# A change to a kernel

A Trainium2 kernel in raw Bass. Each change is traced through the code before it is run; then its result is given, and at the end why.

## The inputs

From the reference program:

~~~python
kernel_name = 'mk_conv_attn_hybrid_d2_conv_nchw128_r4_524494'
~~~

The reference program's inputs, by name, type and shape:

~~~text
x: float32 [8, 32, 16, 16]
L0_conv_w_off: float32 [18, 32, 3, 3]
L0_conv_b_off: float32 [18]
L0_conv_w_dcn: float32 [32, 32, 3, 3]
L1_attn_v_matrix: float32 [4, 8, 1, 32, 32]
L1_attn_q_matrix: float32 [4, 8, 1, 32, 32]
L1_ffn_gate_w: float32 [16, 32]
L1_ffn_gate_b: float32 [16]
L1_ffn_weight1: float32 [16, 33, 128]
L1_ffn_weight2: float32 [16, 129, 32]
~~~

## The kernel

This version passes the check below. Parts that the changes do not touch are left out, as marked.

~~~python
from contextlib import ExitStack
import numpy as np
import concourse.bass as bass
from concourse import mybir
F32 = mybir.dt.float32
ACT = mybir.ActivationFunctionType
ALU = mybir.AluOpType
AX = mybir.AxisListType
B, C, H, W = 8, 32, 16, 16
T = H * W
TAPS, KS = 9, 3
LAYERS, HEADS = 4, 8
E, HID, TOPK = 16, 128, 8
EPS = 1e-5
P = 128
GB = P // C
G = B // GB
HALVES = T // P
HR = H // HALVES
BR = 2
BP = BR * W
QB = HR // BR
WR = 4
WP = WR * W
OC = 2 * TAPS
PAIRS = GB
PN = G * PAIRS
CHUNKS = H - 2 * WR + 1
D = WR + W
HB = 4
RING = 3
def first_row(j, ky):
    return min(max(BR * j - 2 + ky, 0), H - WR)
def constants():
    p = np.arange(P)
    img, ch = p // C, p % C
    t = {}
    t["identity"] = np.eye(P)
    t["same_image"] = (img[:, None] == img[None, :])
    r, col = p // W, p % W
    k = np.arange(TAPS)
    x = col[:, None] + (k % KS - 1)[None]
    t["dx_base"] = x[:, :, None] - np.arange(W)
    y = r[:, None, None] + HR * np.arange(HALVES)[None, :, None] + (k // KS - 1)[None, None]
    low = np.array([[[first_row((HR * h + i) // BR, q // KS) for q in k] for h in range(HALVES)] for i in r])
    t["dy_base"] = (y - low)[..., None] - np.arange(WR)
    t["dy_all"] = y[:, 0, :, None] - np.arange(H)
    t["ones"] = np.ones((P, 1))
    t["first_identity"] = (p[:, None] == ch[None, :])
    t["center"] = (img[:, None] == img[None, :]) * ((ch[:, None] == ch[None, :]) - 1.0 / C)
    t["spread"] = (ch[:, None] == ch[None, :])
    t["image_expert"] = np.tile(img[:, None] == np.arange(GB), (1, E))
    t["quarter_expert"] = (img[:, None] == np.arange(E) % GB)
    t["own_image"] = (p % B)[:, None] == np.arange(B)
    t["expert_columns"] = np.zeros((P, P))
    t["expert_columns"][:E] = np.arange(E)[:, None] == (p // B)[None]
    return {n: np.ascontiguousarray(a.reshape(P, -1).astype(np.float32)) for n, a in t.items()}
FIRST = ("identity", "dx_base", "dy_base")
def build(nc, ap):
    consts = constants()
    first_w = sum(consts[n].shape[1] for n in FIRST)
    all_w = sum(a.shape[1] for a in consts.values())
    with ExitStack() as ctx:
        def sb(name, shape):
            return ctx.enter_context(nc.sbuf_tensor(name, shape, F32))
        def sem(name):
            return ctx.enter_context(nc.semaphore(name))
        table = sb("table", [P, all_w])
        at = {}
# ... lines 70 to 73 left out
        ident = at["identity"]
        same_image3 = at["same_image"].rearrange("p (b c) -> p b c", b=GB)
        x_in = [sb(f"x_in{g}", [P, T]) for g in range(G)]
        w_off = sb("w_off", [P, TAPS, GB * OC])
        b_off = sb("b_off", [GB * OC, 1])
        w_c = sb("w_c", [KS * C, KS, C])
        q_t = sb("q_t", [P, LAYERS, HEADS * C])
        v_d = sb("v_d", [P, LAYERS, HEADS, P])
# ... lines 82 to 90 left out
        gn_mv = sb("gn_mv", [P, G, 2])
        gn_r = sb("gn_r", [P, G, 6])
        gn_pad = [sb(f"gn_pad{g}", [P, H + 2, W + 2]) for g in range(G)]
        gn_x = [sb(f"gn_x{g}", [P, T]) for g in range(G)]
        off_s = sb("off_s", [GB * OC, G * HALVES, P])
        gn_t = [sb(f"gn_t{g}", [P, CHUNKS, P]) for g in range(G)]
        off_t = [sb(f"off_t{g}", [P, HALVES, GB * OC]) for g in range(G)]
        near_max = sb("near_max", [P, G])
        near_n = sb("near_n", [P, 1])
        is_far = ctx.enter_context(nc.sbuf_tensor("is_far", [1, 1], mybir.dt.int32))
# ... lines 101 to 103 left out
        samp = [sb(f"samp{g}", [KS * C, GB, KS, T]) for g in range(G)]
# ... lines 105 to 130 left out
        hid_d = sb("hid_d", [P, 4, 4 * 5 * B])
        ex_d = sb("ex_d", [P, B, C])
        y = [sb(f"y{g}", [P, T]) for g in range(G)]
        bank = [ctx.enter_context(nc.psum_tensor(f"bank{i}", [P, 512], F32)) for i in range(8)]
        ring = bank[:RING]
        smp_ps = bank[3:6]
        conv_ps = bank[6]
        off_cs = [bank[3], bank[4], bank[3], bank[4]]
        off_ps = [bank[5], bank[6], bank[7], bank[6]]
        tok_ps = [bank[7], bank[6]]
        chain_ps = [bank[1], bank[4]]
        ch_ps = [bank[2], bank[3]]
# ... lines 143 to 146 left out
        warm_ps = bank[7]
        s = {n: sem(n) for n in (
            "x0_in", "x1_in", "tab0_in", "tab1_in", "woff_in", "wk_in", "q_in", "vd_in", "ffn_in",
            "warm_set", "hid_set", "eps_set", "pad_set", "gn_var", "gn_std", "pad_done", "flat_done", "off_mm", "off_copy", "off_tr",
            "off_done", "dist", "abs", "hat", "near_max", "near_n", "near_mm", "near_done", "prod", "ring_mm", "evac",
            "smp_mm", "smp0_done", "smp1_done", "co_mm", "x1_done",
            "lg_mm", "top_done", "prob_done", "route_done", "rt_mm", "rt_done",
            "pl_mm", "pl_done", "sp_mm", "sp_done", "hid_mm", "hid_done", "ex_mm", "ex_done",
            "y_mm", "y0_done", "y1_done", "out_done", "vector_op", "act_table")}
# ... lines 156 to 158 left out
                  "move_mm", "move_done", "next_mm", "att_mm", "x2_done"):
            s[n] = [sem(f"{n}{g}") for g in range(G)]
        block = ctx.enter_context(nc.Block())
        BEFORE_WINDOWS = 2
        LEAD = 2
        def ring_use(n):
            return KS * (n + 1) + (KS if n >= BEFORE_WINDOWS else 0)
        WINDOW_USE = (0, KS * (BEFORE_WINDOWS + 1))
        @block.sync
        def _(sp):
            sp.dma_start(x_in[0][:], ap["x"][0]).then_inc(s["x0_in"], 16)
            sp.dma_start(table[:, :first_w], ap["table"][:, :first_w]).then_inc(s["tab0_in"], 16)
            sp.dma_start(b_off[:], ap["b_off"]).then_inc(s["woff_in"], 16)
            sp.dma_start(x_in[1][:], ap["x"][1]).then_inc(s["x1_in"], 16)
            sp.dma_start(table[:, first_w:], ap["table"][:, first_w:]).then_inc(s["tab1_in"], 16)
# ... lines 174 to 185 left out
        FFN_IN = 16 * 6
        @block.gpsimd
        def _(pool):
            pool.memset(warm[:], 0.0).then_inc(s["warm_set"], 1)
            pool.memset(eps[:], EPS).then_inc(s["eps_set"], 1)
            for g in range(G):
                pool.memset(gn_pad[g][:], 0.0).then_inc(s["pad_set"], 1)
            pool.memset(hid_d[:], 0.0).then_inc(s["hid_set"], 1)
        @block.vector
        def _(dve):
            own = {"sem": s["vector_op"], "n": 0}
            def link(ins):
                own["n"] += 1
                ins.then_inc(own["sem"], 1)
                dve.wait_ge(own["sem"], own["n"])
            def issue(ins):
                own["n"] += 1
                ins.then_inc(own["sem"], 1)
                return own["n"]
            def inverse_root(v, q, root_done, n, root, tmp, r, final):
                link(dve.reciprocal(q, v))
                dve.wait_ge(root_done, n)
                squared = issue(dve.scalar_tensor_tensor(out=tmp, in0=root, scalar=-0.5, in1=root, op0=ALU.mult,
                                                         op1=ALU.mult))
                issue(dve.tensor_tensor(r, root, q, ALU.mult))
                dve.wait_ge(own["sem"], squared)
                link(dve.tensor_tensor(tmp, tmp, q, ALU.mult))
                link(dve.scalar_tensor_tensor(out=final, in0=tmp, scalar=1.5, in1=r, op0=ALU.add, op1=ALU.mult))
            def group_norm(g):
                dve.wait_ge(s["x0_in"] if g == 0 else s["x1_in"], 16)
                link(dve.bn_stats(gn_stats[:, g, :], x_in[g][:]))
                r = gn_r
                dve.bn_aggr(gn_mv[:, g, :], gn_stats[:, g, :]).then_inc(s["gn_var"], 1)
                dve.wait_ge(s["gn_var"], g + 1)
                link(dve.tensor_scalar(r[:, g, 0:1], gn_mv[:, g, 1:2], EPS, None, ALU.add))
                inverse_root(r[:, g, 0:1], r[:, g, 2:3], s["gn_std"], g + 1, r[:, g, 1:2], r[:, g, 3:4], r[:, g, 5:6],
                             r[:, g, 4:5])
                dve.wait_ge(s["pad_set"], g + 1)
                dve.tensor_scalar(gn_pad[g][:, 1:H + 1, 1:W + 1], x_in[g][:].rearrange("p (h w) -> p h w", h=H),
                                  gn_mv[:, g, 0:1], r[:, g, 4:5], ALU.subtract, ALU.mult).then_inc(s["pad_done"], 1)
            def distance(g, h, off):
                o = off.rearrange("p (u a) -> p u a", a=2)
                d = hat[g][:, h].rearrange("p (b k) q -> p b k q", b=GB)
                for a, part, base in ((1, slice(WR, D), at["dx_base"]),
                                      (0, slice(0, WR), at["dy_base"][:, h * TAPS * WR:(h + 1) * TAPS * WR])):
                    n = part.stop - part.start
                    dve.tensor_tensor(
                        d[:, :, :, part],
                        base.rearrange("p (k q) -> p k q", k=TAPS).unsqueeze(1).broadcast_to([P, GB, TAPS, n]),
                        o[:, :, a].rearrange("p (b k) -> p b k", b=GB).unsqueeze(3).broadcast_to([P, GB, TAPS, n]),
                        ALU.add).then_inc(s["dist"], 1)
            def hat_values(g, h):
                if g == 0:
                    dve.wait_ge(s["abs"], h + 1)
                else:
                    dve.wait_ge(s["dist"], 2 * (HALVES + h + 1))
                    link(dve.scalar_tensor_tensor(out=hat[g][:, h], in0=hat[g][:, h], scalar=-1.0, in1=hat[g][:, h],
                                                  op0=ALU.mult, op1=ALU.max))
                dve.tensor_scalar(hat[g][:, h], hat[g][:, h], 1.0, 1.0, ALU.min, ALU.subtract).then_inc(s["hat"], 1)
            def largest(g):
                dve.wait_ge(s["off_done"], HALVES * (g + 1))
                dve.tensor_reduce(near_max[:, g:g + 1],
                                  off_t[g][:].rearrange("p h (u a) -> p (h u) a", a=2)[:, :, 0], AX.X, ALU.max,
                                  apply_absolute_value=True).then_inc(s["near_max"], 1)
            def count_near():
                dve.wait_ge(s["near_max"], G)
                dve.tensor_scalar(near_max[:], near_max[:], 1.0, 0.0, ALU.is_le, ALU.add,
                                  accum_out=near_n[:]).then_inc(s["near_n"], 1)
            def decide():
                dve.wait_ge(s["near_mm"], 1)
                dve.tensor_scalar(is_far[:], bank[7][0:1, 0:1], float(G * P), None,
                                  ALU.is_lt).then_inc(s["near_done"], 1)
            def product(n, h):
                g, b = divmod(n, PAIRS)
                if n >= HB:
                    dve.wait_ge(s["ring_mm"], ring_use(n - HB) + KS)
                dve.wait_ge(s["hat"], g * HALVES + h + 1)
                v = hat[g][:, h, b * TAPS:(b + 1) * TAPS, :]
                dve.tensor_tensor(hats[:, n % HB, :, h * WP:(h + 1) * WP].rearrange("p k (r q) -> p k r q", r=WR),
                                  v[:, :, 0:WR].unsqueeze(3).broadcast_to([P, TAPS, WR, W]),
                                  v[:, :, WR:D].unsqueeze(2).broadcast_to([P, TAPS, WR, W]),
                                  ALU.mult).then_inc(s["prod"], 1)
            def sampled(n):
                g, b = divmod(n, PAIRS)
                dve.wait_ge(s["smp_mm"], n + 1)
                dve.tensor_copy(samp[g][:, b, :, P:2 * P],
                                smp_ps[(2 * n + 1) % 3][0:KS * C, 0:KS * P].rearrange("p (k t) -> p k t", k=KS)
                                ).then_inc(s["smp1_done"], 1)
            def x1_sum(g, q):
                dve.wait_ge(q["co_mm"], g + 1)
                dve.tensor_tensor(x1[g][:], conv_ps[:, 0:T], x_in[g][:], ALU.add).then_inc(q["x1_done"], 1)
            def far_hats(g, h):
                o = off_t[g][:, h].rearrange("p (u a) -> p u a", a=2)[:, :, 0]
# ... lines 279 to 296 left out
            def far_convolve(g):
                for h in range(HALVES):
                    if g or h:
                        dve.wait_ge(far["prod"], (g * HALVES + h) * GB * KS)
                    far_hats(g, h)
                    for b in range(GB):
                        for ky in range(KS):
                            far_product(g, h, b, ky)
                x1_sum(g, far)
            seg = lambda a: a.rearrange("p (s c) -> p s c", c=C)
            def ln_variance(n, g):
                st = lambda k: ln_s[:, n, k, g, :]
                dve.wait_ge(s["ln_sq"][g], n + 1)
                dve.tensor_reduce(st(1), seg(ln_sq[g][:]), AX.X, ALU.add).then_inc(s["ln_var"][g], 1)
            def ln_scale(n, g):
                st = lambda k: ln_s[:, n, k, g, :]
                dve.wait_ge(s["ln_var"][g], n + 1)
                link(dve.tensor_scalar(st(2), st(1), 1.0 / C, EPS, ALU.mult, ALU.add))
                inverse_root(st(2), st(4), s["ln_std"][g], n + 1, st(3), st(5), st(0), st(6))
                dve.tensor_tensor(seg(z_t[n][g][:].rearrange("p h q -> p (h q)")), seg(tok_ps[g][:, 0:T]),
                                  st(6).unsqueeze(2).broadcast_to([P, 2 * GB, C]), ALU.mult).then_inc(s["zt_done"][g], 1)
            def gram_start(g):
                dve.wait_ge(s["gram_mm"][g], 1)
                dve.tensor_tensor(gram[g][:], tok_ps[g][:, 0:P], at["same_image"], ALU.mult).then_inc(s["gram_done"][g], 1)
            def chain_part(l, g):
                dve.wait_ge(s["part_mm"][g], l + 1)
                dve.scalar_tensor_tensor(out=part[g][:], in0=chain_ps[g][:, 0:P], scalar=1.0 / (T * HEADS),
                                         in1=at["first_identity"], op0=ALU.mult, op1=ALU.add).then_inc(s["part_done"][g], 1)
            def chain_step(l, g):
                dve.wait_ge(s["step_mm"][g], l + 1)
                dve.tensor_tensor(step[g][:], chain_ps[g][:, P:2 * P], at["same_image"],
                                  ALU.mult).then_inc(s["step_done"][g], 1)
            def chain_gram(l, g):
                dve.wait_ge(s["ga_mm"][g], l + 1)
                dve.tensor_tensor(ga[g][:], rep_ps[g][:, P:2 * P], at["same_image"],
                                  ALU.mult).then_inc(s["ga_done"][g], 1)
            def chain_next(l, g):
                dve.wait_ge(s["next_mm"][g], l + 1)
                dve.tensor_copy(gram[g][:], chain_ps[g][:, 2 * P:3 * P]).then_inc(s["gram_done"][g], 1)
            def x2_sum(g):
                dve.wait_ge(s["att_mm"][g], 1)
                dve.tensor_tensor(x2[g][:], ch_ps[g][:, 0:T], x1[g][:], ALU.add).then_inc(s["x2_done"][g], 1)
            def experts():
# ... lines 340 to 357 left out
                dve.tensor_tensor(pool_e[:].rearrange("p e (g b) -> p g e b", g=G),
                                  bank[5][:, 0:P].rearrange("p (g n) -> p g n", g=G)
                                  .rearrange("p g (e b) -> p g e b", e=E),
                                  at["quarter_expert"].unsqueeze(1).unsqueeze(3).broadcast_to([P, G, E, GB]),
                                  ALU.mult).then_inc(s["sp_done"], 1)
                dve.wait_ge(s["ex_mm"], 1)
                for g in range(G):
                    b = slice(g * GB, (g + 1) * GB)
                    dve.tensor_tensor(ex_d[:, b], bank[7][:, 0:C].unsqueeze(1).broadcast_to([P, GB, C]),
                                      at["own_image"][:, b].unsqueeze(2).broadcast_to([P, GB, C]),
                                      ALU.mult).then_inc(s["ex_done"], 1)
                dve.wait_ge(s["y_mm"], 1)
                dve.tensor_copy(y[0][:], ch_ps[0][:, 0:T]).then_inc(s["y0_done"], 1)
            for g in range(G):
                group_norm(g)
            dve.wait_ge(s["tab0_in"], 16)
            for h in range(HALVES):
                dve.wait_ge(s["off_tr"], h + 1)
                distance(0, h, off_ps[h][:, 0:GB * OC])
            for h in range(HALVES):
                hat_values(0, h)
                product(0, h)
            for n in range(1, PAIRS):
                for h in range(HALVES):
                    product(n, h)
            for h in range(HALVES):
                dve.wait_ge(s["off_tr"], HALVES + h + 1)
                distance(1, h, off_ps[HALVES + h][:, 0:GB * OC])
            for h in range(HALVES):
                hat_values(1, h)
            for g in range(G):
                largest(g)
            count_near()
            for n in range(HB, PN):
                sampled(n - HB)
                for h in range(HALVES):
                    product(n, h)
                if n == PN - 2:
                    decide()
            dve.wait_ge(s["near_done"], 1)
            far_flag = dve.value_load(is_far[0:1, 0:1], min_val=0, max_val=1)
            x1_sum(0, s)
# ... lines 400 to 454 left out
        def _(act):
            act.dma_start(w_off[:], ap["w_off"]).then_inc(s["woff_in"], 16)
            act.wait_ge(s["eps_set"], 1)
            act.activation(prob[:, 0:1], eps[:, 0:1], ACT.Sqrt).then_inc(s["act_table"], 1)
            def group_norm(g):
                act.wait_ge(s["gn_var"], g + 1)
                act.activation(gn_r[:, g, 1:2], gn_mv[:, g, 1:2], ACT.Sqrt, bias=eps[:, 0:1]).then_inc(s["gn_std"], 1)
            def flat(g):
                act.wait_ge(s["pad_done"], g + 1)
                act.copy(gn_x[g][:].rearrange("p (h w) -> p h w", h=H),
                         gn_pad[g][:, 1:H + 1, 1:W + 1]).then_inc(s["flat_done"], 1)
            def offsets(i):
                act.wait_ge(s["off_mm"], i + 1)
                if i == 0:
                    act.wait_ge(s["woff_in"], 32)
                act.activation(off_s[:, i, :], off_cs[i][0:GB * OC, 0:P], ACT.Identity,
                               bias=b_off[:, 0:1]).then_inc(s["off_copy"], 1)
            def magnitude(g, h):
                i = g * HALVES + h
                act.wait_ge(s["dist"], 2 * (i + 1))
                act.activation(hat[g][:, h], hat[g][:, h], ACT.Abs).then_inc(s["abs"], 1)
            def keep_offsets(g, h):
                i = g * HALVES + h
                act.wait_ge(s["dist"], 2 * (i + 1))
                act.copy(off_t[g][:, h], off_ps[i][:, 0:GB * OC]).then_inc(s["off_done"], 1)
            def windows(g):
                for i in range(KS):
                    act.wait_ge(s["ring_mm"], WINDOW_USE[g] + i + 1)
                    act.copy(gn_t[g][:, KS * i:KS * (i + 1)].rearrange("p w q -> p (w q)"),
                             ring[i][:, 0:KS * P]).then_inc(s["evac"], 1)
            def weights(n):
                if n >= 2:
                    act.wait_ge(s["smp_mm"], n - 1)
                for i in range(KS):
                    act.wait_ge(s["ring_mm"], ring_use(n) + i + 1)
                    act.copy(wts[:, n % 2, i * KS * P:(i + 1) * KS * P], ring[i][:, 0:KS * P]).then_inc(s["evac"], 1)
            def sampled(n):
                g, b = divmod(n, PAIRS)
                act.wait_ge(s["smp_mm"], n + 1)
                act.copy(samp[g][:, b, :, 0:P],
                         smp_ps[2 * n % 3][0:KS * C, 0:KS * P].rearrange("p (k t) -> p k t", k=KS)
                         ).then_inc(s["smp0_done"], 1)
            def far_convolve(g):
                act.wait_ge(s["x1_done"], g + 1)
                for h in range(HALVES):
                    for b in range(GB):
                        u = (g * HALVES + h) * GB + b
                        for ky in range(KS):
                            n = u * KS + ky
                            act.wait_ge(far["ring_mm"], n + 1)
                            for i in range(2):
                                act.copy(far_wts[:, i, :], ring[i][:, 0:KS * P]).then_inc(far["evac"], 1)
                        act.wait_ge(far["smp_mm"], u + 1)
                        act.copy(samp[g][:, b, :, h * P:(h + 1) * P],
                                 smp_ps[0][0:KS * C, 0:KS * P].rearrange("p (k t) -> p k t", k=KS)
                                 ).then_inc(far["smp_done"], 1)
            def ln_square(n, g):
                act.wait_ge(s["ln_mm"][g], n + 1)
                act.activation(ln_sq[g][:], tok_ps[g][:, 0:T], ACT.Square).then_inc(s["ln_sq"][g], 1)
            def ln_root(n, g):
                act.wait_ge(s["ln_var"][g], n + 1)
                act.activation(ln_s[:, n, 3, g, :], ln_s[:, n, 1, g, :], ACT.Sqrt, bias=eps[:, 0:1],
                               scale=1.0 / C).then_inc(s["ln_std"][g], 1)
            def z_copy(n, g):
                act.wait_ge(s["z_tr"][g], n + 1)
                act.copy(z[n][g][:], (ch_ps, tok_ps)[n][g][:, 0:T]).then_inc(s["z_done"][g], 1)
            def chain_heads(l, g):
                act.wait_ge(s["qg_mm"][g], l + 1)
                act.copy(qg[g][:], tok_ps[g][:, 0:HEADS * C]).then_inc(s["qg_done"][g], 1)
            def chain_repeat(l, g):
                act.wait_ge(s["rep_mm"][g], l + 1)
                act.copy(gram_r[g][:], rep_ps[g][:, 0:P]).then_inc(s["rep_done"][g], 1)
            def chain_next(l, g):
                act.wait_ge(s["next_mm"][g], l + 1)
                act.copy(gram[g][:], chain_ps[g][:, 2 * P:3 * P]).then_inc(s["gram_done"][g], 1)
            def chain_move(l, g):
                act.wait_ge(s["move_mm"][g], l + 1)
                act.copy(z[0][g][:], ch_ps[g][:, 0:T]).then_inc(s["move_done"][g], 1)
            for g in range(G):
                group_norm(g)
            flat(0)
            offsets(0)
            flat(1)
            offsets(1)
            magnitude(0, 0)
            magnitude(0, 1)
            windows(0)
            keep_offsets(0, 0)
            keep_offsets(0, 1)
            offsets(2)
            offsets(3)
            weights(0)
            weights(1)
            sampled(0)
            windows(1)
            keep_offsets(1, 0)
            weights(2)
            keep_offsets(1, 1)
            for n in range(1, PAIRS):
                sampled(n)
                weights(n + 2)
            act.wait_ge(s["near_done"], 1)
            far_flag = act.value_load(is_far[0:1, 0:1], min_val=0, max_val=1)
            act.br_ne(far_flag, 0, on_true="act_far0", on_false="act_near0")
# ... lines 559 to 629 left out
        def _(pe):
            def keep_busy(n):
                pe.wait_ge(s["warm_set"], 1)
                for _ in range(n):
                    pe.matmul(warm_ps[:, 0:T], warm[:, 0:P], warm[:], start=True, stop=True)
            def fill(n, out):
                for _ in range(n):
                    pe.matmul(out[:, 0:P], warm[:, 0:P], warm[:, 0:P], start=True, stop=True)
            def offsets(i, taps):
                g, h = divmod(i, HALVES)
                if taps.start == 0:
                    pe.wait_ge(s["pad_done"], g + 1)
                    if i == 0:
                        pe.wait_ge(s["woff_in"], 32)
                    if i >= 2:
                        pe.wait_ge(s["off_copy"], i - 1)
                for k in taps:
                    dy, dx = divmod(k, KS)
                    mm = pe.matmul(off_cs[i][0:GB * OC, 0:P].rearrange("p (r q) -> p r q", r=HR), w_off[:, k, :],
                                   gn_pad[g][:, h * HR + dy:h * HR + dy + HR, dx:dx + W],
                                   start=(k == 0), stop=(k == TAPS - 1))
                if taps.stop == TAPS:
                    mm.then_inc(s["off_mm"], 1)
            def offset_back(i):
                pe.wait_ge(s["off_copy"], i + 1)
                if i == G * HALVES - 1:
                    pe.wait_ge(s["off_done"], HALVES)
                pe.transpose(off_ps[i][:, 0:GB * OC], off_s[:, i, :],
                             ident[0:GB * OC, 0:GB * OC]).then_inc(s["off_tr"], 1)
            def ring_free(use):
                if use >= RING:
                    pe.wait_ge(s["evac"], use - RING + 1)
            def windows(g, parts):
                pe.wait_ge(s["flat_done"], g + 1)
                for i in parts:
                    ring_free(WINDOW_USE[g] + i)
                    for k in range(KS):
                        r = i * KS + k
                        mm = pe.transpose(ring[i][:, k * P:(k + 1) * P], gn_x[g][:, r * W:(r + 2 * WR) * W], ident)
                    mm.then_inc(s["ring_mm"], 1)
            def transposes(n):
                pe.wait_ge(s["prod"], HALVES * (n + 1))
                for ky in range(KS):
                    ring_free(ring_use(n) + ky)
                    for kx in range(KS):
                        mm = pe.transpose(ring[ky][:, kx * P:(kx + 1) * P], hats[:, n % HB, ky * KS + kx, :], ident)
                    mm.then_inc(s["ring_mm"], 1)
            def sample(n):
                g, b = divmod(n, PAIRS)
                if n == 1:
                    pe.wait_ge(s["off_done"], 1)
                if n:
                    pe.wait_ge(s["smp0_done"], n)
                    if n > 1:
                        pe.wait_ge(s["smp1_done"], n - 1)
                w = wts[:, n % 2, :].rearrange("q (y k m) -> q y k m", y=KS, k=KS)
                pe.wait_ge(s["evac"], ring_use(n) + KS)
                if n == PAIRS:
                    pe.wait_ge(s["evac"], WINDOW_USE[1] + KS)
                for j in range(QB):
                    cols = slice(j * BP, (j + 1) * BP)
                    for ky in range(KS):
                        for h in range(HALVES):
                            rows = slice(h * WP, (h + 1) * WP)
                            chunk = first_row(h * QB + j, ky) - h * WR
                            mm = pe.matmul(
                                smp_ps[(2 * n + h) % 3][ky * C:(ky + 1) * C, 0:KS * P]
                                .rearrange("p (k t) -> p k t", k=KS)[:, :, cols],
                                gn_t[g][rows, chunk, b * C:(b + 1) * C], w[rows, ky, :, cols], start=True, stop=True,
                                tile_position=(h * WP, ky * C))
                mm.then_inc(s["smp_mm"], 1)
            def contract(g, q):
                if q is far:
                    pe.wait_ge(far["smp_done"], GB * HALVES * (g + 1))
                else:
                    pe.wait_ge(s["smp0_done"], PAIRS * (g + 1))
                    pe.wait_ge(s["smp1_done"], PAIRS * (g + 1))
                    if g == 0:
                        pe.wait_ge(s["wk_in"], 16)
                if g:
                    pe.wait_ge(q["x1_done"], g)
                for k in range(KS):
                    for b in range(GB):
                        mm = pe.matmul(conv_ps[b * C:(b + 1) * C, 0:T], w_c[:, k, :], samp[g][:, b, k, :],
                                       start=(k == 0), stop=(k == KS - 1), tile_position=(0, b * C))
                mm.then_inc(q["co_mm"], 1)
            def count_near():
                pe.wait_ge(s["tab1_in"], 16)
                pe.wait_ge(s["near_n"], 1)
                pe.matmul(bank[7][0:1, 0:1], near_n[:], at["ones"], start=True, stop=True).then_inc(s["near_mm"], 1)
            def far_convolve(g):
                pe.wait_ge(s["x1_done"], g + 1)
                if g == 0:
                    pe.wait_ge(s["evac"], ring_use(PAIRS + 1) + KS)
                else:
                    pe.wait_ge(s["rep_done"][0], 1)
                    pe.wait_ge(s["part_done"][0], 1)
                    pe.wait_ge(s["z_done"][0], 1)
                flat = far_prod[:].rearrange("p k (i m) -> p k i m", i=2)
                for h in range(HALVES):
                    for b in range(GB):
                        u = (g * HALVES + h) * GB + b
                        for ky in range(KS):
                            n = u * KS + ky
                            pe.wait_ge(far["prod"], n + 1)
                            if n:
                                pe.wait_ge(far["evac"], 2 * n)
                            for i in range(2):
                                for kx in range(KS):
                                    mm = pe.transpose(ring[i][:, kx * P:(kx + 1) * P], flat[:, kx, i, :], ident)
                            mm.then_inc(far["ring_mm"], 1)
                            if ky == 0 and u:
                                pe.wait_ge(far["smp_done"], u)
                            pe.wait_ge(far["evac"], 2 * (n + 1))
                            for i in range(2):
                                mm = pe.matmul(smp_ps[0][ky * C:(ky + 1) * C, 0:KS * P],
                                               gn_t[g][:, i * (CHUNKS - 1), b * C:(b + 1) * C], far_wts[:, i, :],
                                               start=(i == 0), stop=(i == 1), tile_position=(0, ky * C))
                        mm.then_inc(far["smp_mm"], 1)
                contract(g, far)
                pe.wait_ge(far["x1_done"], g + 1)
# ... lines 751 to 760 left out
            def gram_start(g):
                pe.wait_ge(s["zt_done"][g], 1)
                for h in range(2):
                    mm = pe.matmul(tok_ps[g][:, 0:P], z_t[0][g][:, h, :], z_t[0][g][:, h, :], start=(h == 0), stop=(h == 1))
                mm.then_inc(s["gram_mm"][g], 1)
            def z_back(n, g):
                pe.wait_ge(s["zt_done"][g], n + 1)
                for h in range(2):
                    mm = pe.transpose((ch_ps, tok_ps)[n][g][:, h * P:(h + 1) * P], z_t[n][g][:, h, :], ident)
                mm.then_inc(s["z_tr"][g], 1)
            def chain_heads(l, g):
                pe.wait_ge(s["gram_done"][g], l + 1)
                pe.matmul(tok_ps[g][:, 0:HEADS * C], gram[g][:], q_t[:, l, :], start=True, stop=True).then_inc(s["qg_mm"][g], 1)
# ... lines 774 to 784 left out
            def chain_step(l, g):
                pe.wait_ge(s["part_done"][g], l + 1)
                pe.matmul(chain_ps[g][:, P:2 * P], at["spread"], part[g][:], start=True, stop=True).then_inc(s["step_mm"][g], 1)
            def chain_repeat(l, g):
                pe.matmul(rep_ps[g][:, 0:P], at["spread"], gram[g][:], start=True, stop=True).then_inc(s["rep_mm"][g], 1)
            def chain_gram(l, g):
                pe.wait_ge(s["rep_done"][g], l + 1)
                pe.matmul(rep_ps[g][:, P:2 * P], gram_r[g][:], part[g][:], start=True,
                          stop=True).then_inc(s["ga_mm"][g], 1)
# ... lines 794 to 803 left out
            def chain_next(l, g):
                pe.wait_ge(s["step_done"][g], l + 1)
                pe.wait_ge(s["ga_done"][g], l + 1)
                pe.matmul(chain_ps[g][:, 2 * P:3 * P], step[g][:], ga[g][:], start=True, stop=True).then_inc(s["next_mm"][g], 1)
            def attend(g):
                pe.wait_ge(s["step_done"][g], LAYERS)
                pe.wait_ge(s["move_done"][g], LAYERS - 1)
                pe.matmul(ch_ps[g][:, 0:T], step[g][:], z[0][g][:], start=True, stop=True).then_inc(s["att_mm"][g], 1)
            def gate_bias(m):
                if m == 0:
                    pe.wait_ge(s["ffn_in"], FFN_IN)
                pe.matmul(logit_ps[m][:, 0:T], at["expert_columns"][0:E, :], gate_b[:], start=True, stop=False)
            def gate_start(m):
                pe.wait_ge(s["z_done"][0], 2)
                pe.matmul(logit_ps[m][:, 0:T], gate_w[:, 0, :], z[1][0][:], start=False, stop=False)
            def keep_sum(g):
                pe.wait_ge(s["x2_done"][g], 1)
                pe.matmul(ch_ps[g][:, 0:T], ident, x2[g][:], start=True, stop=False)
            def experts():
# ... lines 823 to 854 left out
                for e in range(4):
                    for q in range(4):
                        mm = pe.matmul(bank[7][q * 4 * B:(q + 1) * 4 * B, 0:C], hid_d[:, q, e * 4 * B:(e + 1) * 4 * B],
                                       w2[:, 4 * q + e, :], start=False, stop=(e == 3),
                                       tile_position=(0, q * 4 * B), skip_group_check=True)
                mm.then_inc(s["ex_mm"], 1)
                fill(2, bank[0])
                for g in range(G):
                    pe.wait_ge(s["ex_done"], g + 1)
                    pe.matmul(ch_ps[g][:, 0:T], ex_d[:, g * GB:(g + 1) * GB, :].rearrange("p b o -> p (b o)"), route[:],
                              start=False, stop=True).then_inc(s["y_mm"], 1)
            keep_busy(7)
            offsets(0, range(0, TAPS))
            offsets(1, range(0, KS))
            pe.wait_ge(s["tab0_in"], 16)
            offset_back(0)
            offsets(1, range(KS, TAPS))
            windows(0, range(0, 1))
            offset_back(1)
            windows(0, range(1, KS))
            offsets(2, range(0, TAPS))
            offsets(3, range(0, KS))
            offset_back(2)
            offsets(3, range(KS, TAPS))
            def unit(n):
                transposes(n)
                if n == 0:
                    offset_back(3)
                if n == PAIRS:
                    count_near()
            unit(0)
            unit(1)
            sample(0)
            windows(1, range(KS))
            for n in range(BEFORE_WINDOWS, PAIRS + 1):
                unit(n)
                sample(n - 1)
            unit(PAIRS + 1)
            contract(0, s)
            pe.wait_ge(s["near_done"], 1)
            far_flag = pe.value_load(is_far[0:1, 0:1], min_val=0, max_val=1)
# ... lines 896 to 981 left out
def kernel(x, L0_conv_w_off, L0_conv_b_off, L0_conv_w_dcn, L1_attn_v_matrix, L1_attn_q_matrix,
# ... lines 983 to 988 left out
    a = {"table": np.concatenate([consts[n] for n in names], axis=1)}
    a["x"] = np.asarray(x).reshape(G, P, T)
    wo = np.asarray(L0_conv_w_off).reshape(OC, C, TAPS).transpose(1, 2, 0)
    w = np.zeros((GB, C, TAPS, GB, OC), f)
    for b in range(GB):
        w[b, :, :, b] = wo
    a["w_off"] = w.reshape(P, TAPS, GB * OC)
    a["b_off"] = np.tile(np.asarray(L0_conv_b_off), GB)[:, None]
    a["w_c"] = np.ascontiguousarray(np.asarray(L0_conv_w_dcn).transpose(2, 1, 3, 0)).reshape(KS * C, KS, C)
    q = np.asarray(L1_attn_q_matrix)[:, :, 0].transpose(3, 0, 1, 2).reshape(C, LAYERS, HEADS * C)
    a["q_t"] = np.tile(q, (GB, 1, 1))
# ... lines 1000 to 1016 left out
    ap = {n: nc.dram_tensor("in_" + n, v.shape, F32, kind="ExternalInput").ap() for n, v in a.items()}
    ap["out"] = nc.dram_tensor("out", (G, P, T), F32, kind="ExternalOutput").ap()
# ... lines 1019 to 1022 left out
~~~

## The check

Each version is built for the chip and then run in the instruction-level simulator with its race detector on. The run must end, and the outputs must be finite and agree with the reference within bounds. A version can fail by a data race, a semaphore race, a deadlock, NaN or inf, wrong values, a read of memory that it has not written, or a refusal by the build. The simulator fills memory that was never written with NaN and refuses most reads of bytes that still belong to an earlier tile.

## Change 1, to the kernel above

~~~diff
--- before.py
+++ after.py
@@ -46,6 +46,7 @@
     t["dy_base"] = (y - low)[..., None] - np.arange(WR)
     t["dy_all"] = y[:, 0, :, None] - np.arange(H)
     t["ones"] = np.ones((P, 1))
+    t["fold"] = (ch[:, None] == np.arange(OC)[None, :])
     t["first_identity"] = (p[:, None] == ch[None, :])
     t["center"] = (img[:, None] == img[None, :]) * ((ch[:, None] == ch[None, :]) - 1.0 / C)
     t["spread"] = (ch[:, None] == ch[None, :])
@@ -55,7 +56,7 @@
     t["expert_columns"] = np.zeros((P, P))
     t["expert_columns"][:E] = np.arange(E)[:, None] == (p // B)[None]
     return {n: np.ascontiguousarray(a.reshape(P, -1).astype(np.float32)) for n, a in t.items()}
-FIRST = ("identity", "dx_base", "dy_base")
+FIRST = ("identity", "fold", "dx_base", "dy_base")
 def build(nc, ap):
     consts = constants()
     first_w = sum(consts[n].shape[1] for n in FIRST)
@@ -74,8 +75,8 @@
         ident = at["identity"]
         same_image3 = at["same_image"].rearrange("p (b c) -> p b c", b=GB)
         x_in = [sb(f"x_in{g}", [P, T]) for g in range(G)]
-        w_off = sb("w_off", [P, TAPS, GB * OC])
-        b_off = sb("b_off", [GB * OC, 1])
+        w_off = sb("w_off", [P, TAPS, C])
+        b_off = sb("b_off", [P, 1])
         w_c = sb("w_c", [KS * C, KS, C])
         q_t = sb("q_t", [P, LAYERS, HEADS * C])
         v_d = sb("v_d", [P, LAYERS, HEADS, P])
@@ -92,7 +93,7 @@
         gn_r = sb("gn_r", [P, G, 6])
         gn_pad = [sb(f"gn_pad{g}", [P, H + 2, W + 2]) for g in range(G)]
         gn_x = [sb(f"gn_x{g}", [P, T]) for g in range(G)]
-        off_s = sb("off_s", [GB * OC, G * HALVES, P])
+        off_s = [sb(f"off_s{g}", [P, GB, T]) for g in range(G)]
         gn_t = [sb(f"gn_t{g}", [P, CHUNKS, P]) for g in range(G)]
         off_t = [sb(f"off_t{g}", [P, HALVES, GB * OC]) for g in range(G)]
         near_max = sb("near_max", [P, G])
@@ -135,7 +136,7 @@
         ring = bank[:RING]
         smp_ps = bank[3:6]
         conv_ps = bank[6]
-        off_cs = [bank[3], bank[4], bank[3], bank[4]]
+        off_cs = bank[3:5]
         off_ps = [bank[5], bank[6], bank[7], bank[6]]
         tok_ps = [bank[7], bank[6]]
         chain_ps = [bank[1], bank[4]]
@@ -147,9 +148,9 @@
         warm_ps = bank[7]
         s = {n: sem(n) for n in (
             "x0_in", "x1_in", "tab0_in", "tab1_in", "woff_in", "wk_in", "q_in", "vd_in", "ffn_in",
-            "warm_set", "hid_set", "eps_set", "pad_set", "gn_var", "gn_std", "pad_done", "flat_done", "off_mm", "off_copy", "off_tr",
+            "warm_set", "hid_set", "eps_set", "pad_set", "gn_var", "gn_std", "pad_done", "flat_done", "flat1_done", "off_mm", "off_copy", "off_tr",
             "off_done", "dist", "abs", "hat", "near_max", "near_n", "near_mm", "near_done", "prod", "ring_mm", "evac",
-            "smp_mm", "smp0_done", "smp1_done", "co_mm", "x1_done",
+            "smp_mm", "smp0_done", "smp1_done", "smp1_second", "co_mm", "x1_done",
             "lg_mm", "top_done", "prob_done", "route_done", "rt_mm", "rt_done",
             "pl_mm", "pl_done", "sp_mm", "sp_done", "hid_mm", "hid_done", "ex_mm", "ex_done",
             "y_mm", "y0_done", "y1_done", "out_done", "vector_op", "act_table")}
@@ -159,7 +160,7 @@
                   "move_mm", "move_done", "next_mm", "att_mm", "x2_done"):
             s[n] = [sem(f"{n}{g}") for g in range(G)]
         block = ctx.enter_context(nc.Block())
-        BEFORE_WINDOWS = 2
+        BEFORE_WINDOWS = 0
         LEAD = 2
         def ring_use(n):
             return KS * (n + 1) + (KS if n >= BEFORE_WINDOWS else 0)
@@ -223,6 +224,9 @@
                 dve.wait_ge(s["pad_set"], g + 1)
                 dve.tensor_scalar(gn_pad[g][:, 1:H + 1, 1:W + 1], x_in[g][:].rearrange("p (h w) -> p h w", h=H),
                                   gn_mv[:, g, 0:1], r[:, g, 4:5], ALU.subtract, ALU.mult).then_inc(s["pad_done"], 1)
+            def flat():
+                dve.tensor_scalar(gn_x[1][:], x_in[1][:], gn_mv[:, 1, 0:1], gn_r[:, 1, 4:5], ALU.subtract,
+                                  ALU.mult).then_inc(s["flat1_done"], 1)
             def distance(g, h, off):
                 o = off.rearrange("p (u a) -> p u a", a=2)
                 d = hat[g][:, h].rearrange("p (b k) q -> p b k q", b=GB)
@@ -270,7 +274,7 @@
                 dve.wait_ge(s["smp_mm"], n + 1)
                 dve.tensor_copy(samp[g][:, b, :, P:2 * P],
                                 smp_ps[(2 * n + 1) % 3][0:KS * C, 0:KS * P].rearrange("p (k t) -> p k t", k=KS)
-                                ).then_inc(s["smp1_done"], 1)
+                                ).then_inc(s["smp1_second"], 1)
             def x1_sum(g, q):
                 dve.wait_ge(q["co_mm"], g + 1)
                 dve.tensor_tensor(x1[g][:], conv_ps[:, 0:T], x_in[g][:], ALU.add).then_inc(q["x1_done"], 1)
@@ -368,8 +372,12 @@
                                       ALU.mult).then_inc(s["ex_done"], 1)
                 dve.wait_ge(s["y_mm"], 1)
                 dve.tensor_copy(y[0][:], ch_ps[0][:, 0:T]).then_inc(s["y0_done"], 1)
+            def both_halves(n):
+                for h in range(HALVES):
+                    product(n, h)
             for g in range(G):
                 group_norm(g)
+            flat()
             dve.wait_ge(s["tab0_in"], 16)
             for h in range(HALVES):
                 dve.wait_ge(s["off_tr"], h + 1)
@@ -377,23 +385,22 @@
             for h in range(HALVES):
                 hat_values(0, h)
                 product(0, h)
-            for n in range(1, PAIRS):
-                for h in range(HALVES):
-                    product(n, h)
+            both_halves(1)
             for h in range(HALVES):
                 dve.wait_ge(s["off_tr"], HALVES + h + 1)
                 distance(1, h, off_ps[HALVES + h][:, 0:GB * OC])
-            for h in range(HALVES):
-                hat_values(1, h)
+            both_halves(2)
+            hat_values(1, 0)
+            both_halves(3)
+            hat_values(1, 1)
+            both_halves(4)
+            both_halves(5)
             for g in range(G):
                 largest(g)
             count_near()
-            for n in range(HB, PN):
-                sampled(n - HB)
-                for h in range(HALVES):
-                    product(n, h)
-                if n == PN - 2:
-                    decide()
+            both_halves(6)
+            decide()
+            both_halves(7)
             dve.wait_ge(s["near_done"], 1)
             far_flag = dve.value_load(is_far[0:1, 0:1], min_val=0, max_val=1)
             x1_sum(0, s)
@@ -459,16 +466,19 @@
             def group_norm(g):
                 act.wait_ge(s["gn_var"], g + 1)
                 act.activation(gn_r[:, g, 1:2], gn_mv[:, g, 1:2], ACT.Sqrt, bias=eps[:, 0:1]).then_inc(s["gn_std"], 1)
-            def flat(g):
-                act.wait_ge(s["pad_done"], g + 1)
-                act.copy(gn_x[g][:].rearrange("p (h w) -> p h w", h=H),
-                         gn_pad[g][:, 1:H + 1, 1:W + 1]).then_inc(s["flat_done"], 1)
-            def offsets(i):
-                act.wait_ge(s["off_mm"], i + 1)
-                if i == 0:
+            def flat():
+                act.wait_ge(s["pad_done"], 1)
+                act.copy(gn_x[0][:].rearrange("p (h w) -> p h w", h=H),
+                         gn_pad[0][:, 1:H + 1, 1:W + 1]).then_inc(s["flat_done"], 1)
+            def offsets(g):
+                act.wait_ge(s["off_mm"], g + 1)
+                if g == 0:
                     act.wait_ge(s["woff_in"], 32)
-                act.activation(off_s[:, i, :], off_cs[i][0:GB * OC, 0:P], ACT.Identity,
-                               bias=b_off[:, 0:1]).then_inc(s["off_copy"], 1)
+                for h in range(HALVES):
+                    for i in range(2):
+                        act.activation(off_s[g][:, 2 * i:2 * i + 2, h * P:(h + 1) * P],
+                                       off_cs[i][:].rearrange("p (b t) -> p b t", b=2)[:, :, h * P:(h + 1) * P],
+                                       ACT.Identity, bias=b_off[:, 0:1]).then_inc(s["off_copy"], 1)
             def magnitude(g, h):
                 i = g * HALVES + h
                 act.wait_ge(s["dist"], 2 * (i + 1))
@@ -494,6 +504,10 @@
                 act.copy(samp[g][:, b, :, 0:P],
                          smp_ps[2 * n % 3][0:KS * C, 0:KS * P].rearrange("p (k t) -> p k t", k=KS)
                          ).then_inc(s["smp0_done"], 1)
+            def sampled_second(n):
+                act.copy(samp[0][:, n, :, P:2 * P],
+                         smp_ps[(2 * n + 1) % 3][0:KS * C, 0:KS * P].rearrange("p (k t) -> p k t", k=KS)
+                         ).then_inc(s["smp1_done"], 1)
             def far_convolve(g):
                 act.wait_ge(s["x1_done"], g + 1)
                 for h in range(HALVES):
@@ -532,26 +546,25 @@
                 act.copy(z[0][g][:], ch_ps[g][:, 0:T]).then_inc(s["move_done"][g], 1)
             for g in range(G):
                 group_norm(g)
-            flat(0)
+            flat()
             offsets(0)
-            flat(1)
-            offsets(1)
+            windows(0)
             magnitude(0, 0)
             magnitude(0, 1)
-            windows(0)
             keep_offsets(0, 0)
             keep_offsets(0, 1)
-            offsets(2)
-            offsets(3)
+            offsets(1)
+            windows(1)
             weights(0)
             weights(1)
             sampled(0)
-            windows(1)
+            sampled_second(0)
+            weights(2)
             keep_offsets(1, 0)
-            weights(2)
             keep_offsets(1, 1)
             for n in range(1, PAIRS):
                 sampled(n)
+                sampled_second(n)
                 weights(n + 2)
             act.wait_ge(s["near_done"], 1)
             far_flag = act.value_load(is_far[0:1, 0:1], min_val=0, max_val=1)
@@ -635,32 +648,36 @@
             def fill(n, out):
                 for _ in range(n):
                     pe.matmul(out[:, 0:P], warm[:, 0:P], warm[:, 0:P], start=True, stop=True)
-            def offsets(i, taps):
+            def offsets(g):
+                pe.wait_ge(s["pad_done"], g + 1)
+                if g == 0:
+                    pe.wait_ge(s["woff_in"], 32)
+                else:
+                    pe.wait_ge(s["off_copy"], 2 * HALVES)
+                for k in range(TAPS):
+                    dy, dx = divmod(k, KS)
+                    j = k % 4
+                    for b in range(GB):
+                        rows = slice(b * C, (b + 1) * C)
+                        mm = pe.matmul(off_cs[b // 2][j * C:(j + 1) * C, b % 2 * T:(b % 2 + 1) * T]
+                                       .rearrange("p (r q) -> p r q", r=H), w_off[rows, k, :],
+                                       gn_pad[g][rows, dy:dy + H, dx:dx + W], start=(k < 4), stop=(k + 4 >= TAPS),
+                                       tile_position=(b * C, j * C), skip_group_check=True)
+                mm.then_inc(s["off_mm"], 1)
+            def offset_back(i):
                 g, h = divmod(i, HALVES)
-                if taps.start == 0:
-                    pe.wait_ge(s["pad_done"], g + 1)
-                    if i == 0:
-                        pe.wait_ge(s["woff_in"], 32)
-                    if i >= 2:
-                        pe.wait_ge(s["off_copy"], i - 1)
-                for k in taps:
-                    dy, dx = divmod(k, KS)
-                    mm = pe.matmul(off_cs[i][0:GB * OC, 0:P].rearrange("p (r q) -> p r q", r=HR), w_off[:, k, :],
-                                   gn_pad[g][:, h * HR + dy:h * HR + dy + HR, dx:dx + W],
-                                   start=(k == 0), stop=(k == TAPS - 1))
-                if taps.stop == TAPS:
-                    mm.then_inc(s["off_mm"], 1)
-            def offset_back(i):
-                pe.wait_ge(s["off_copy"], i + 1)
+                pe.wait_ge(s["off_copy"], 2 * (i + 1))
                 if i == G * HALVES - 1:
                     pe.wait_ge(s["off_done"], HALVES)
-                pe.transpose(off_ps[i][:, 0:GB * OC], off_s[:, i, :],
-                             ident[0:GB * OC, 0:GB * OC]).then_inc(s["off_tr"], 1)
+                for b in range(GB):
+                    mm = pe.matmul(off_ps[i][:, b * OC:(b + 1) * OC], off_s[g][:, b, h * P:(h + 1) * P], at["fold"],
+                                   start=True, stop=True)
+                mm.then_inc(s["off_tr"], 1)
             def ring_free(use):
                 if use >= RING:
                     pe.wait_ge(s["evac"], use - RING + 1)
             def windows(g, parts):
-                pe.wait_ge(s["flat_done"], g + 1)
+                pe.wait_ge(s["flat_done"] if g == 0 else s["flat1_done"], 1)
                 for i in parts:
                     ring_free(WINDOW_USE[g] + i)
                     for k in range(KS):
@@ -680,8 +697,10 @@
                     pe.wait_ge(s["off_done"], 1)
                 if n:
                     pe.wait_ge(s["smp0_done"], n)
-                    if n > 1:
+                    if 1 < n <= PAIRS + 1:
                         pe.wait_ge(s["smp1_done"], n - 1)
+                    elif n > PAIRS + 1:
+                        pe.wait_ge(s["smp1_second"], n - 1 - PAIRS)
                 w = wts[:, n % 2, :].rearrange("q (y k m) -> q y k m", y=KS, k=KS)
                 pe.wait_ge(s["evac"], ring_use(n) + KS)
                 if n == PAIRS:
@@ -703,7 +722,7 @@
                     pe.wait_ge(far["smp_done"], GB * HALVES * (g + 1))
                 else:
                     pe.wait_ge(s["smp0_done"], PAIRS * (g + 1))
-                    pe.wait_ge(s["smp1_done"], PAIRS * (g + 1))
+                    pe.wait_ge(s["smp1_done"] if g == 0 else s["smp1_second"], PAIRS)
                     if g == 0:
                         pe.wait_ge(s["wk_in"], 16)
                 if g:
@@ -864,32 +883,23 @@
                     pe.matmul(ch_ps[g][:, 0:T], ex_d[:, g * GB:(g + 1) * GB, :].rearrange("p b o -> p (b o)"), route[:],
                               start=False, stop=True).then_inc(s["y_mm"], 1)
             keep_busy(7)
-            offsets(0, range(0, TAPS))
-            offsets(1, range(0, KS))
+            offsets(0)
             pe.wait_ge(s["tab0_in"], 16)
+            windows(0, range(KS))
             offset_back(0)
-            offsets(1, range(KS, TAPS))
-            windows(0, range(0, 1))
             offset_back(1)
-            windows(0, range(1, KS))
-            offsets(2, range(0, TAPS))
-            offsets(3, range(0, KS))
+            offsets(1)
+            windows(1, range(KS))
             offset_back(2)
-            offsets(3, range(KS, TAPS))
-            def unit(n):
+            transposes(0)
+            offset_back(3)
+            transposes(1)
+            sample(0)
+            for n in range(2, PAIRS + 2):
                 transposes(n)
-                if n == 0:
-                    offset_back(3)
-                if n == PAIRS:
-                    count_near()
-            unit(0)
-            unit(1)
-            sample(0)
-            windows(1, range(KS))
-            for n in range(BEFORE_WINDOWS, PAIRS + 1):
-                unit(n)
-                sample(n - 1)
-            unit(PAIRS + 1)
+                if n <= PAIRS:
+                    sample(n - 1)
+            count_near()
             contract(0, s)
             pe.wait_ge(s["near_done"], 1)
             far_flag = pe.value_load(is_far[0:1, 0:1], min_val=0, max_val=1)
@@ -989,11 +999,12 @@
     a = {"table": np.concatenate([consts[n] for n in names], axis=1)}
     a["x"] = np.asarray(x).reshape(G, P, T)
     wo = np.asarray(L0_conv_w_off).reshape(OC, C, TAPS).transpose(1, 2, 0)
-    w = np.zeros((GB, C, TAPS, GB, OC), f)
-    for b in range(GB):
-        w[b, :, :, b] = wo
-    a["w_off"] = w.reshape(P, TAPS, GB * OC)
-    a["b_off"] = np.tile(np.asarray(L0_conv_b_off), GB)[:, None]
+    w = np.zeros((GB, C, TAPS, C), f)
+    w[:, :, :, :OC] = wo
+    a["w_off"] = w.reshape(P, TAPS, C)
+    w = np.zeros((P, 1), f)
+    w[:OC, 0] = np.asarray(L0_conv_b_off)
+    a["b_off"] = w
     a["w_c"] = np.ascontiguousarray(np.asarray(L0_conv_w_dcn).transpose(2, 1, 3, 0)).reshape(KS * C, KS, C)
     q = np.asarray(L1_attn_q_matrix)[:, :, 0].transpose(3, 0, 1, 2).reshape(C, LAYERS, HEADS * C)
     a["q_t"] = np.tile(q, (GB, 1, 1))
~~~

### Trace

1. The diff, hunk by hunk.
- `constants`: new table `fold` [128, 18], 1 where `ch == o`; moved into `FIRST`, so it arrives under `tab0_in`.
- Shapes: `w_off` [128, 9, 32], `b_off` [128, 1], `off_s[g]` [128, 4, 256].
- `off_cs = bank[3:5]`; new semaphores `flat1_done`, `smp1_second`.
- `BEFORE_WINDOWS = 0`: `ring_use(n) = 3n + 6`, `WINDOW_USE = (0, 3)`.
- Vector: new `flat()` writes `gn_x[1]`; `sampled` increments `smp1_second`; products reordered; `sampled(0..3)` dropped.
- Scalar: `flat()` for group 0 only; `offsets(g)` makes four activations; new `sampled_second`; new order.
- Tensor: `offsets(g)` becomes 36 tiled matmuls; `offset_back` becomes four matmuls with `fold`; waits in `windows`, `sample`, `contract` changed; new order.
- Host: `w_off`, `b_off` repacked with zero padding.

2. Intended arithmetic of `offsets`. Tap k goes to quadrant `j = k % 4`; image b goes to bank `3 + b // 2`, columns `b % 2 * 256` onward. Quadrant 0 is to sum taps 0, 4, 8; quadrant 1 taps 1, 5; quadrant 2 taps 2, 6; quadrant 3 taps 3, 7. `fold` then sums the four quadrants over the contraction, and `b_off` is non-zero on partitions 0..17 only, so the bias counts once. The design is consistent provided each quadrant accumulates.

3. Do the accumulation flags hold? `start=(k < 4)`, with b the inner loop. The Trainium skill, page "PSUM — Partial Sum Buffer", states that a starting matmul clears the written-bits of the whole 2 KiB bank on the quadrants it writes, and that a non-starting matmul overwrites where the bit is clear. Bank 3, quadrant 0:
- k=0, b=0, start: bits cleared, columns 0..255 written and set.
- k=0, b=1, start: bits of all 512 columns cleared; columns 256..511 written and set. Columns 0..255 keep tap 0 data with clear bits.
- k=4, b=0, no start: bits clear, so tap 4 overwrites tap 0.
- k=4, b=1: bits set, adds.
- k=8, b=0: bits now set, adds. Result is tap 4 + tap 8.

Quadrants 1, 2, 3 lose taps 1, 2, 3 for b=0 in the same manner (k=5, 6, 7 overwrite), and bank 4 repeats it for b=2 against b=3. Images b=0 and b=2 of both groups lose taps 0..3 of 9 from their offsets. The values remain finite. `skip_group_check=True` is passed, and the simulator follows the written-bits, so the loss shows as wrong offsets on every schedule.

4. Is there a bank conflict inside that loop? `tile_position=(b * C, j * C)`: b=0 and b=1 are row tiles 0 and 32, issued back to back into `off_cs[0]`, same quadrant j, with no wait between them. The same PSUM page says that different row tiles cannot access one bank at the same time, that software must synchronise them, and that two such writes into one bank and quadrant raise the collision error. In the old code the tiled matmuls avoided this: `sample` sends row tile h to `smp_ps[(2 * n + h) % 3]`, a separate bank per row tile, and `contract` uses row 0 throughout. The new loop is the one printed place where two row tiles meet in a bank and quadrant with nothing between them: (k=0, b=0) then (k=0, b=1), at the second matmul of `offsets(0)`. This is an unordered PSUM bank conflict, met before any value is compared.

5. Operand legality. `w_off[rows, k, :]` is [32, 32] from partition 32b, the moving operand starts at the same partition, output starts at 32j, N = 256: positions match. `offset_back`: stationary [128, 128], moving `fold` [128, 18], output [128, 18] at columns 18b; each is a single start/stop matmul, so cleared bits cost nothing. All 128 partitions and 512 columns of banks 3 and 4 are written by k=0..3, so the activations read written bytes. Growth of `off_s` is 8 KiB against 2 KiB; the total cannot be formed.

6. `off_copy` counts: four per group, order (h0,i0), (h0,i1), (h1,i0), (h1,i1). `offset_back(i)` waits for `2 * (i + 1)` = 2, 4, 6, 8, covering both banks of half h. `offsets(1)` waits for 4, after the last read of banks 3 and 4. `sample(0)` writes banks 3 and 4 after `offset_back(3)` waited for 8.

7. Vector `flat()` reads `gn_r[:, 1, 4:5]`, whose writer sits in `link(...)`, and `gn_mv`, behind `gn_var`. `windows(1)` waits on `flat1_done`. Closed.

8. Ring: uses 0..2 windows(0), 3..5 windows(1), 6..8 n=0, 21..23 n=5. Tensor order is windows 0, windows 1, transposes 0..5; Scalar order is windows 0, windows 1, weights 0..5. `ring_mm` and `evac` therefore count in the same order as the use numbers; `product(4)` waits for `ring_mm` 9, the end of `transposes(0)`.

9. Cycle check. Scalar `magnitude(0, h)` needs `dist` 2, 4, from `off_tr` 1, 2, which Tensor gives after windows(0) without further Scalar work. Scalar `offsets(1)` follows `keep_offsets(0, *)`; `offset_back(3)` needs `off_done` 2 and `prod` 2 earlier, both available. Vector `distance(1, 1)` needs `off_tr` 4, given after `transposes(0)`. `keep_offsets(1, *)` needs `dist` 6, 8; `weights(2)` needs `prod` 6, after those. `largest(1)` needs `off_done` 4, given before `sampled(1)`. `both_halves(6)` needs `ring_mm` 15; `decide` needs `near_mm`, issued after `transposes(5)`, which needs `prod` 12. `both_halves(7)` needs 18. No cycle in the printed lines.

10. Two-engine bank pairs. `sample(1)` writes bank 5 (h=0): `off_done >= 1` covers the Scalar read of `off_ps[0]`. It writes bank 3 (h=1) after `smp0_done >= 1`. `sample(2)` writes banks 4, 5 after `smp1_done >= 1`, `smp0_done >= 2`. `count_near` writes bank 7 after `near_n`, behind `off_done` 4. `contract(0)` writes bank 6 after `smp0_done` 4, issued by Scalar after `keep_offsets(1, 1)`, which waited for `dist` 8. `offset_back(2)` writes bank 7 on the same queue as `keep_busy`. `sampled_second(n)` relies on the `smp_mm` wait in `sampled(n)` just before it, which holds the queue.

11. The callers of Vector `sampled(n)` for n ≥ 4 and the far branches are left out; `smp1_second` counts from there cannot be run.

12. Two faults stand, both in Tensor `offsets` and both on every schedule. The row-tile conflict of step 4 occurs at the second matmul of `offsets(0)`; the lost taps of step 3 begin at k=4 and surface only at the final comparison. The conflict comes first, and with the race detector on, the run is expected to stop there as a PSUM bank conflict; should the detector treat same-queue matmuls as ordered, the version would instead end with wrong values.

Verdict before the run: it fails with a data race (chance of passing: 3 in 100).

### Result

The version failed with a data race.

~~~text
PsumBankConflict: PSUM bank conflict (core 0): PE WRITE(bank3) and the earlier PE WRITE(bank3) both use PSUM bank 3, partitions 0-31, and nothing orders them: the earlier instruction is PE instruction #8 and engine PE is only synchronized with PE instructions through #0. PSUM collision: two Tensor Engine matmuls from different row tiles (stationary operands at SBUF partitions 0 and 32, tiling mode 32x32) write the same PSUM bank quadrant (partitions 0-31 and 0-31) without ordering. The PE array runs different row tiles of one tiling mode concurrently; on trn2 this is NRT error 1004 (PSUM_COLLISION) at 4 or more fp32 columns per matmul and silently wrong sums at 1-2 columns.
Prior Instruction I-904 :  PE Matmult wait:S[woff_in]>=32 out=[dt.float32@bank3_set:[[512, 32], [1, 256]]] in=[dt.float32@gn_pad0_set:[[324, 32], [18, 16], [1, 16]], dt.float32@w_off_set:[[288, 32], [1, 32]]] start_tensor_calc=True stop_tensor_calc=False tile_size=(32, 32) tile_position=(0, 0) 
Current Instruction I-905 :  PE Matmult out=[dt.float32@bank3_set+256:[[512, 32], [1, 256]]] in=[dt.float32@gn_pad0_set+10368:[[324, 32], [18, 16], [1, 16]], dt.float32@w_off_set+9216:[[288, 32], [1, 32]]] start_tensor_calc=True stop_tensor_calc=False tile_size=(32, 32) tile_position=(32, 0) 
~~~

## Trying a fix

Step 4 found this: instructions #8 and I-905 are taps k=0 of b=0 and b=1, row tiles 0 and 32, both in bank 3. A repair here can put an awaited completion between such row tiles, and separate the accumulation groups for step 3; bank 4 then gets both for b=2 and b=3.

~~~diff
--- before.py
+++ after.py
@@ -472,5 +472,5 @@
                          gn_pad[0][:, 1:H + 1, 1:W + 1]).then_inc(s["flat_done"], 1)
             def offsets(g):
-                act.wait_ge(s["off_mm"], g + 1)
+                act.wait_ge(s["off_mm"], 2 * (g + 1))
                 if g == 0:
                     act.wait_ge(s["woff_in"], 32)
@@ -655,14 +655,17 @@
                 else:
                     pe.wait_ge(s["off_copy"], 2 * HALVES)
-                for k in range(TAPS):
-                    dy, dx = divmod(k, KS)
-                    j = k % 4
-                    for b in range(GB):
-                        rows = slice(b * C, (b + 1) * C)
-                        mm = pe.matmul(off_cs[b // 2][j * C:(j + 1) * C, b % 2 * T:(b % 2 + 1) * T]
-                                       .rearrange("p (r q) -> p r q", r=H), w_off[rows, k, :],
-                                       gn_pad[g][rows, dy:dy + H, dx:dx + W], start=(k < 4), stop=(k + 4 >= TAPS),
-                                       tile_position=(b * C, j * C), skip_group_check=True)
-                mm.then_inc(s["off_mm"], 1)
+                for part in range(2):
+                    if part:
+                        pe.wait_ge(s["off_mm"], 2 * g + 1)
+                    for k in range(TAPS):
+                        dy, dx = divmod(k, KS)
+                        j = k % 4
+                        for b in range(part, GB, 2):
+                            rows = slice(b * C, (b + 1) * C)
+                            mm = pe.matmul(off_cs[b // 2][j * C:(j + 1) * C, b % 2 * T:(b % 2 + 1) * T]
+                                           .rearrange("p (r q) -> p r q", r=H), w_off[rows, k, :],
+                                           gn_pad[g][rows, dy:dy + H, dx:dx + W], start=(k < 4), stop=(k + 4 >= TAPS),
+                                           tile_position=(b * C, j * C), skip_group_check=True)
+                    mm.then_inc(s["off_mm"], 1)
             def offset_back(i):
                 g, h = divmod(i, HALVES)
~~~

Images 0 and 2 finish all nine taps in banks 3 and 4 before images 1 and 3 start there. The later starts clear bits but keep finished data, so no tap is lost. `off_mm` now reaches 2 and 4, and Scalar waits for those. `offsets(1)` follows four `off_copy` increments, which order its row tiles too. The extra wait needs only earlier Tensor work. Left-out consumers of `smp1_second` and the far branches remain the chief risk, so a pass is likely. Chance of passing: 80 in 100.

The patched version passed the check.

The run confirms, in the simulator and not on a chip, that the patched lines fit together with the left-out ones it executed. What is left out is the callers of Vector `sampled(n)`, which increment `smp1_second`; its consumers, in Tensor `sample` and `contract`, are printed. An awaited completion is also not the only repair: a separate bank for each row tile, as `sample` gives its two row tiles, would keep both the writes and the accumulation groups apart. The patch cures the fault. The single wait per group gives up part of an overlap: row tiles 0 and 64 no longer run beside 32 and 96, even where their banks differ. The tiling and the `fold` sum stay. No run tested the accumulation groups apart from the wait.

## Why change 1 failed

The rule that decides the case comes from the Trainium skill, page "PSUM — Partial Sum Buffer": different row tiles may not access one bank at once, and software must synchronise them. Disjoint columns do not help. Before the change each offset matmul contracted over all 128 rows, so the loop had no row tiles to keep apart.

The fault is real on a chip too. At 256 fp32 columns per matmul, the page and the message both give error 1004 when such writes overlap.

The trace in hindsight. Step 4 decided it, and its reading holds. The first result settles the doubt in step 12: the detector does not treat same-queue matmuls from different row tiles of one tiling mode as ordered when they write the same bank and quadrant.

Step 3 follows from the PSUM page's written-bit rule, but no run shows the lost taps alone: the first run stopped before them, and the patched version removes both faults at once. The pass agrees with the fold arithmetic of step 2, the operand positions of step 5 and the waits of steps 6 to 10, with `off_mm` now counting two per group. Step 11 rightly left the callers of Vector `sampled(n)` for n ≥ 4 open.

To carry over. When a matmul loop gains a `tile_position` whose row varies, list the bank and quadrant of each output and check that two row tiles of one tiling mode never share one without a wait or an explicit drain. Where two accumulation groups share a bank and quadrant, also check that the second `start` does not clear the first group's written-bits before that group has finished.
